# A change to a kernel

A Trainium2 kernel in Tile for eight cores. Each change is traced through the code before it is run; then its result is given, and at the end why.

## The inputs

From the reference program:

~~~python
kernel_name = 'mk_decoder_postln_d1_seqx_r4_93de76'
~~~

The reference program's inputs, by name, type and shape, before any split over the cores:

~~~text
x: bfloat16 [8, 256, 512]
ctx_2048: bfloat16 [8, 256, 512]
L0_attn_Wq: bfloat16 [512, 512]
L0_attn_Wk: bfloat16 [512, 512]
L0_attn_Wv: bfloat16 [512, 512]
L0_attn_Wo: bfloat16 [512, 512]
L0_attn_Wdown: bfloat16 [32, 32]
L0_attn_Wup: bfloat16 [32, 32]
L0_xattn_decay: bfloat16 [1, 16, 1]
L0_ffn_gate_cp: bfloat16 [8134]
L0_ffn_up_cp: bfloat16 [8134]
L0_ffn_down_cp: bfloat16 [8134]
~~~

## The kernel

This version passes the check below. Lines that stand in the diff are not repeated here, as marked.

~~~python
import numpy as np
import ml_dtypes
import concourse.bass as bass
from concourse import mybir
BF = mybir.dt.bfloat16
F32 = mybir.dt.float32
AF = mybir.ActivationFunctionType
OP = mybir.AluOpType
AX = mybir.AxisListType
GROUPS = [list(range(8))]
NC_PTS = 8134
N_W = 1 << 20
STEP = (NC_PTS - 1) / (N_W - 1)
EPS = 1e-5
SC = 2.0 ** -30
RCLAMP = 1e24 * SC
VMAX = float(np.finfo(np.float32).max) / 512 * SC * SC
PAD = 2 + 3 * NC_PTS + 16
def input_shard_spec():
# ... lines 20 to 25 stand in the diff
        0.5 * (-f + 2 * f * f - f ** 3),
        0.5 * (2 - 5 * f * f + 3 * f ** 3),
        0.5 * (f + 4 * f * f - 3 * f ** 3),
        0.5 * (-f * f + f ** 3),
    ])
def _base(r):
    return 1016 * r + (5 * r) // 8 - 2
def _spline_tables():
    p = np.arange(128.0)
    s = (p - 63.5) / 64
    basis = np.stack([s ** 0, s, 2 * s ** 2 - 1, 4 * s ** 3 - 3 * s])
    pinv = np.linalg.pinv(basis.T)
    q = np.arange(8192)
    t0 = 128 * q * STEP
    i0 = np.minimum(np.floor(t0).astype(int), NC_PTS - 2)
    d = t0 - i0
    u = d[None, :] + STEP * p[:, None]
    c0 = np.einsum("kp,jpq->jkq", pinv, _catmull(u))
    c1 = np.einsum("kp,jpq->jkq", pinv, _catmull(u - 1))
    seg0 = np.zeros((5, 4, 8192))
    seg1 = np.zeros((5, 4, 8192))
    seg0[:4] = c0
    seg1[1:] = c1
    high = u >= 1
    first = (d + STEP * 64 < 1) | (i0 >= NC_PTS - 2)
    high[:, i0 >= NC_PTS - 2] = False
    a = np.where(first, seg0, seg1)
    b = np.where(first, seg1 - seg0, seg0 - seg1)
    mask = np.where(first[None], high, ~high)
    table = np.zeros((8, 2, 2, 4, 8, 512), np.float32)
    for r in range(8):
        for half in range(2):
            qq = 1024 * r + 512 * half + np.arange(512)
            t = np.arange(512)
            start = _base(r) + 127 * (4 * half + t // 128) + t % 128
            for o in range(5):
                c = i0[qq] - 1 + o
                live = (np.abs(a[o][:, qq]).sum(0) + np.abs(b[o][:, qq]).sum(0)) > 0
                c = np.clip(c, 0, NC_PTS - 1)
                j = c - start
                assert np.all((j[live] >= 0) & (j[live] < 8)), (r, half, o)
                for kind, co in ((0, a), (1, b)):
                    for k in range(4):
                        tt = t[live]
                        np.add.at(table[r, half, kind, k], (j[live], tt), co[o, k, qq][live])
    table = table.reshape(8, 128, 512)
    lhs = np.zeros((2, 2, 4, 8, 128), np.float32)
# ... lines 73 to 79 stand in the diff
    x_d = ins["x"]
    ctx_d = ins["ctx_2048"]
    out = outs[0]
    table, basis, mask = _spline_tables()
# ... lines 84 to 163 stand in the diff
                    PE.matmul(T[:, half], lhsT=spl_l[lo:lo + 32, :], rhs=prod[lo:lo + 32, :],
                              start=True, stop=(kind == 1))
            tmp = sb.tile([128, 2, 512], BF, name="spl_tmp", bufs=2)
            DVE.tensor_tensor(out=tmp[:], in0=B[:], in1=msk[:].rearrange("p (h t) -> p h t", h=2), op=OP.mult)
            for half in range(2):
                PE.matmul(A[:, half], lhsT=ident, rhs=tmp[:, half], start=False, stop=True)
            fl = A[:].rearrange("p h t -> p (h t)")
# ... lines 171 to 324 stand in the diff
            DVE.bn_stats(out=st6[:], in_=src)
            DVE.bn_aggr(out=mv[:], in_=st6[:])
            return mv
        def rsqrt(src, name):
# ... lines 329 to 390 stand in the diff
~~~

## The check

Each version is built for the chip and then run in the instruction-level simulator with its race detector on. The run must end, and the outputs must be finite and agree with the reference within bounds. A version can fail by a data race, a semaphore race, a deadlock, NaN or inf, wrong values, a read of memory that it has not written, or a refusal by the build. The simulator fills memory that was never written with NaN and refuses most reads of bytes that still belong to an earlier tile. Tile gives a tile its slot at its first write; tiles of one tag take their slots in the order in which the code first writes them, while other ready work may be reordered; a deadlock over slots is found when the kernel is built. The race detector takes semaphore waits and drains, with what follows from them, as order. Queue order serves between TensorE's matmuls and transposes, except in the row-tile case below; on another engine it does not order a compute instruction's write after an earlier compute instruction's read, whatever the distance. It also counts as data races, when nothing orders them, two engines on one PSUM bank and 32-partition quadrant, reads included; two matmuls from different row tiles of one tiling mode into one bank and quadrant; and two Pool instructions in which different Q7 cores both read or both write the same 16 partitions, the cores being counted from each operand's start partition. A wait on an engine's compute instruction covers its earlier compute instructions. Most reads of SBUF or PSUM bytes last written under another tensor's name are refused, padding included.

## Change 1, to the kernel above

~~~diff
--- before.py
+++ after.py
@@ -20,6 +20,10 @@
     return {
         "x": (("core_a", "core_b", "hbm"), None, None),
         "ctx_2048": (("core_a", "core_b", "hbm"), None, None),
+        "L0_attn_Wq": (("core_a", "core_b"), "hbm"),
+        "L0_attn_Wk": (("core_a", "core_b"), "hbm"),
+        "L0_attn_Wv": (("core_a", "core_b"), "hbm"),
+        "L0_attn_Wo": (("core_a", "core_b"), "hbm"),
     }
 def _catmull(f):
     return np.stack([
@@ -73,7 +77,7 @@
     lhs[:] = basis[None, None, :, None, :]
     lhs = lhs.reshape(128, 128).astype(ml_dtypes.bfloat16)
     mask = mask.astype(np.float32).reshape(128, 8, 1024).transpose(1, 0, 2)
-    return table, lhs, np.ascontiguousarray(mask).astype(ml_dtypes.bfloat16)
+    return table.astype(ml_dtypes.bfloat16), lhs, np.ascontiguousarray(mask).astype(np.uint8)
 def kernel(tc, ins, outs):
     nc = tc.nc
     PE, DVE, ACT, POOL, SP = nc.tensor, nc.vector, nc.scalar, nc.gpsimd, nc.sync
@@ -84,80 +88,134 @@
     bf = ml_dtypes.bfloat16
     tab_d = nc.inline_tensor(table, name="spl_table")
     mask_d = nc.inline_tensor(mask, name="spl_mask")
-    cst = np.zeros((128, 8, 128), np.float32)
-    cst[:, 0] = np.eye(128)
-    cst[:, 1] = basis.astype(np.float32)
-    cst[:, 2] = np.kron(np.eye(4), np.ones((32, 32)))
-    cst[:, 3] = 1.0
-    cst[:32, 4] = np.tile(np.eye(32), (1, 4))
-    cst[:4, 5] = np.kron(np.eye(4), np.ones((1, 32)))
-    for m in range(3):
-        for h in range(2):
-            for j in range(8):
-                cst[32 * m + j, 6 + h, [64 * h + 8 * kk + j for kk in range(8)]] = 1.0
+    cst = np.zeros((128, 136), np.float32)
+    cst[:, :128] = np.eye(128)
+    cst[:, 128:132] = np.kron(np.eye(4), np.ones((32, 1)))
     cst_d = nc.inline_tensor(cst.astype(bf), name="consts")
+    bas = np.zeros((128, 320), np.float32)
+    bas[:, :128] = basis.astype(np.float32)
+    bas[:8, 128:192] = np.tile(np.eye(8), (1, 8))
+    bas[:4, 192:320] = np.kron(np.eye(4), np.ones((1, 32)))
+    bas_d = nc.inline_tensor(bas.astype(bf), name="spl_basis")
     pad_d = nc.dram_tensor("cp_pad", [PAD], BF)
-    pid = nc.gpsimd.partition_id()
-    scale = 1.0 / np.sqrt(32.0)
+    scale = float(1.0 / np.sqrt(32.0))
     from contextlib import ExitStack
     with ExitStack() as top:
         sb = top.enter_context(tc.tile_pool(name="sb", bufs=1))
-        ps_stack = ExitStack()
-        psA = ps_stack.enter_context(tc.tile_pool(name="psA", bufs=2, space=bass.MemoryType.PSUM))
-        psS = ps_stack.enter_context(tc.tile_pool(name="psS", bufs=1, space=bass.MemoryType.PSUM))
-        psT = ps_stack.enter_context(tc.tile_pool(name="psT", bufs=2, space=bass.MemoryType.PSUM))
+        psS = top.enter_context(tc.tile_pool(name="psS", bufs=3, space=bass.MemoryType.PSUM))
+        psA = top.enter_context(tc.tile_pool(name="psA", bufs=2, space=bass.MemoryType.PSUM))
+        def bank(shape, dt=F32):
+            return psA.tile(shape, dt, name="a", tag="a")
+        def two_banks(shape):
+            return psS.tile(shape, F32, name="s", tag="s")
+        def evac(eng, o, i):
+            if eng is ACT:
+                ACT.copy(out=o, in_=i)
+            else:
+                eng.tensor_copy(out=o, in_=i)
+        allQK = sb.tile([128, 8, 2, 2, 128], BF, name="allQK")
+        allVO = sb.tile([128, 8, 2, 2, 128], BF, name="allVO")
+        allGU = sb.tile([128, 8, 2, 1024], BF, name="allGU")
+        allD = sb.tile([128, 8, 1024], BF, name="allD")
+        every = [sb.tile([128, 8, 512], BF, name=f"every{t}") for t in range(2)]
+        cc = top.enter_context(tc.collective(
+            replica_groups=GROUPS, sems=6,
+            shared_outs=[allQK[:], allVO[:], allGU[:], allD[:], every[0][:], every[1][:]]))
+        wqk = sb.tile([128, 2, 256], BF, name="wqk")
+        wvo = sb.tile([128, 2, 256], BF, name="wvo")
+        c_sb = sb.tile([128, 136], BF, name="c_sb")
+        wds = sb.tile([128, 32], BF, name="wds")
+        wus = sb.tile([128, 32], BF, name="wus")
         x_sb = sb.tile([128, 2, 512], BF, name="x_sb")
+        ctx_sb = sb.tile([128, 2, 512], BF, name="ctx_sb")
+        b_sb = sb.tile([128, 320], BF, name="b_sb")
+        spl_l = b_sb[:, 0:128]
+        dec = sb.tile([4, 4], BF, name="dec")
+        cps = [ins[n] for n in ("L0_ffn_gate_cp", "L0_ffn_up_cp", "L0_ffn_down_cp")]
+        ident = c_sb[:, 0:128]
+        def stacked(w):
+            return bass.AP(w.tensor, w.offset, [[0, 4], [32, 32], [1, 32]])
+        wd_d, wu_d = ins["L0_attn_Wdown"], ins["L0_attn_Wup"]
+        SP.dma_start(out=wqk[:, 0], in_=ins["L0_attn_Wq"][:, :])
+        ACT.dma_start(out=c_sb[:], in_=cst_d[:])
+        SP.dma_start(out=wqk[:, 1], in_=ins["L0_attn_Wk"][:, :])
+        ACT.dma_start(out=wds[:], in_=stacked(wd_d[:, :]))
+        SP.dma_start(out=pad_d[2:2 + NC_PTS], in_=cps[0][:])
+        ACT.dma_start(out=pad_d[2 + NC_PTS:2 + 2 * NC_PTS], in_=cps[1][:])
+        SP.dma_start(out=wvo[:, 0], in_=ins["L0_attn_Wv"][:, :])
+        ACT.dma_start(out=wvo[:, 1], in_=ins["L0_attn_Wo"][:, :])
+        SP.dma_start(out=pad_d[2 + 2 * NC_PTS:2 + 3 * NC_PTS], in_=cps[2][:])
+        ACT.dma_start(out=wus[:], in_=stacked(wu_d[:, :]))
         SP.dma_start(out=x_sb[:], in_=x_d[0].rearrange("(t p) d -> p t d", p=128))
-        c_sb = sb.tile([128, 8, 128], BF, name="c_sb")
-        ACT.dma_start(out=c_sb[:], in_=cst_d[:])
-        ident, spl_l, bdm, ones = c_sb[:, 0], c_sb[:, 1], c_sb[:, 2], c_sb[:, 3]
-        cps = [ins[n] for n in ("L0_ffn_gate_cp", "L0_ffn_up_cp", "L0_ffn_down_cp")]
+        ACT.dma_start(out=b_sb[:], in_=bas_d[:])
+        with nc.allow_non_contiguous_dma(reason="16 elements"):
+            ACT.dma_start(out=dec[:], in_=ins["L0_xattn_decay"].rearrange("a (c h) b -> h (a c b)", h=4))
+        SP.dma_start(out=ctx_sb[:], in_=ctx_d[0].rearrange("(t p) d -> p t d", p=128))
         POOL.dma_start(out=pad_d[0:2], in_=cps[0][0:2])
         POOL.dma_start(out=pad_d[2 + 3 * NC_PTS:], in_=cps[0][0:PAD - 2 - 3 * NC_PTS])
-        for m in range(3):
-            POOL.dma_start(out=pad_d[2 + m * NC_PTS:2 + (m + 1) * NC_PTS], in_=cps[m][:])
-        wq_sb = sb.tile([128, 4, 512], BF, name="wq_sb")
-        SP.dma_start(out=wq_sb[:], in_=ins["L0_attn_Wq"].rearrange("(g p) d -> p g d", p=128))
-        wdu = sb.tile([32, 2, 32], BF, name="wdu")
-        ACT.dma_start(out=wdu[:, 0], in_=ins["L0_attn_Wdown"][:, :])
-        ACT.dma_start(out=wdu[:, 1], in_=ins["L0_attn_Wup"][:, :])
-        wk_sb = sb.tile([128, 4, 512], BF, name="wk_sb")
-        ACT.dma_start(out=wk_sb[:], in_=ins["L0_attn_Wk"].rearrange("(g p) d -> p g d", p=128))
-        tab = sb.tile([128, 512], F32, name="tab")
+        pid = POOL.partition_id()
+        tab = sb.tile([128, 512], BF, name="tab")
         POOL.dma_start(out=tab[:], in_=tab_d[bass.ds(pid, 1), :, :].rearrange("a p t -> (a p) t"))
-        msk = sb.tile([128, 1024], BF, name="msk")
+        msk = sb.tile([128, 1024], mybir.dt.uint8, name="msk")
         POOL.dma_start(out=msk[:], in_=mask_d[bass.ds(pid, 1), :, :].rearrange("a p t -> (a p) t"))
-        wv_sb = sb.tile([128, 4, 512], BF, name="wv_sb")
-        SP.dma_start(out=wv_sb[:], in_=ins["L0_attn_Wv"].rearrange("(g p) d -> p g d", p=128))
-        dec = sb.tile([4, 4], BF, name="dec")
-        with nc.allow_non_contiguous_dma(reason="16 elements"):
-            ACT.dma_start(out=dec[:], in_=ins["L0_xattn_decay"].rearrange("a (c h) b -> h (a c b)", h=4))
-        ctx_sb = sb.tile([128, 2, 512], BF, name="ctx_sb")
-        ACT.dma_start(out=ctx_sb[:], in_=ctx_d[0].rearrange("(t p) d -> p t d", p=128))
-        wo_sb = sb.tile([128, 4, 512], BF, name="wo_sb")
-        SP.dma_start(out=wo_sb[:], in_=ins["L0_attn_Wo"].rearrange("(g p) d -> p g d", p=128))
         base = pid * 1016 + (pid * 5) // 8
-        cpw = sb.tile([96, 1024], BF, name="cpw")
+        cpw = sb.tile([8, 3, 1024], BF, name="cpw")
         for m in range(3):
             src0 = pad_d[bass.ds(base + m * NC_PTS, 1)]
             POOL.dma_start(
-                out=cpw[32 * m:32 * m + 8, :].rearrange("j (b s) -> j b s", b=8),
+                out=cpw[:, m, :].rearrange("j (b s) -> j b s", b=8),
                 in_=bass.AP(src0.tensor, src0.offset, [[1, 8], [127, 8], [1, 128]]))
         mhalf = sb.tile([128, 1], F32, name="mhalf")
         DVE.memset(mhalf[:], -0.5)
-        negm = sb.tile([128, 4, 2, 128], BF, name="negm")
-        POOL.memset(negm[:], 0.0)
+        ones = sb.tile([128, 128], BF, name="ones")
+        DVE.memset(ones[:], 1.0)
+        negm = sb.tile([128, 2, 4, 128], BF, name="negm")
+        DVE.memset(negm[:], 0.0)
+        v_aug = sb.tile([128, 2, 16, 33], BF, name="v_aug")
+        DVE.memset(v_aug[:, :, :, 32:33], 1.0)
+        def block_diag(src, name):
+            o = sb.tile([128, 128], BF, name=name)
+            DVE.tensor_tensor(out=o[:].rearrange("p (b r) -> p b r", b=4),
+                              in0=src[:].rearrange("p (o r) -> p o r", o=1).to_broadcast([128, 4, 32]),
+                              in1=c_sb[:, 128:132].rearrange("p (b o) -> p b o", o=1).to_broadcast([128, 4, 32]), op=OP.mult)
+            return o
+        def fold(w, rhs, dst, eng):
+            pw = bank([128, 2, 2, 128])
+            for c in range(2):
+                for i in range(2):
+                    PE.matmul(pw[:, c, i], lhsT=w[:, i, 128 * c:128 * c + 128], rhs=rhs[i], start=True, stop=True)
+            evac(eng, dst[:], pw[:])
+        bdq = block_diag(wds, "bdq")
+        mineQK = sb.tile([128, 2, 2, 128], BF, name="mineQK")
+        fold(wqk, (bdq[:], bdq[:]), mineQK, DVE)
+        cc.remote_dma_broadcast_einops(allQK[:], mineQK[:], remote_sem=cc.sems[0], repeat="R p c i o -> S p R c i o")
+        cc.wait_inc(cc.sems[0], 16, acquire=[allQK[:]])
+        bdu = block_diag(wus, "bdu")
+        bdv = sb.tile([128, 128], BF, name="bdv")
+        bdqT = sb.tile([128, 128], BF, name="bdqT")
+        pt = bank([128, 128], BF)
+        PE.transpose(pt[:], bdq[:], ident)
+        ACT.copy(out=bdqT[:], in_=pt[:])
+        pt = bank([128, 128])
+        PE.matmul(pt[:], lhsT=bdqT[:], rhs=bdu[:], start=True, stop=True)
+        ACT.copy(out=bdv[:], in_=pt[:])
+        mineVO = sb.tile([128, 2, 2, 128], BF, name="mineVO")
+        fold(wvo, (bdv[:], ident), mineVO, ACT)
+        cc.remote_dma_broadcast_einops(allVO[:], mineVO[:], remote_sem=cc.sems[1], repeat="R p c i o -> S p R c i o")
+        cc.wait_inc(cc.sems[1], 16, acquire=[allVO[:]])
+        def across(W, c, i):
+            return W[:].rearrange("p (oc h) c i o -> p oc h c i o", h=2)[:, :, c // 2, c % 2, i]
         mineW = sb.tile([128, 3, 1024], BF, name="mineW")
-        prods = []
+        rep = b_sb[0:8, 128:192]
         def spline(m):
-            prod = sb.tile([128, 512], BF, name=f"prod{m}")
-            pr = psA.tile([128, 512], F32, name="a", tag="a")
+            prod = sb.tile([128, 512], BF, name="prod", bufs=2)
+            pr = bank([128, 512])
             for h in range(2):
-                PE.matmul(pr[:], lhsT=c_sb[32 * m:32 * m + 8, 6 + h], rhs=cpw[32 * m:32 * m + 8, 512 * h:512 * h + 512],
-                          start=(h == 0), stop=(h == 1))
+                PE.matmul(pr[64 * h:64 * h + 64], lhsT=rep, rhs=cpw[:, m, 512 * h:512 * h + 512], start=True, stop=True,
+                          tile_position=(0, 64 * h), skip_group_check=True)
             DVE.tensor_tensor(out=prod[:], in0=pr[:], in1=tab[:], op=OP.mult)
-            A = psT.tile([128, 2, 512], F32, name="st", tag="st")
-            B = psT.tile([128, 2, 512], F32, name="st", tag="st")
+            A = two_banks([128, 2, 512])
+            B = two_banks([128, 2, 512])
             for half in range(2):
                 for kind, T in ((0, A), (1, B)):
                     lo = 64 * half + 32 * kind
@@ -171,154 +229,105 @@
             w = 4 if m < 2 else 16
             ACT.copy(out=mineW[:, m].rearrange("p (c i) -> p c i", c=w),
                      in_=fl.rearrange("p (i c) -> p c i", c=w))
-        def transposeX(src, dst):
-            pt = psA.tile([128, 4, 256], BF, name="a", tag="a")
+        def transposed(src):
+            pt = bank([128, 4, 256], BF)
             for t in range(2):
                 for c in range(4):
                     PE.transpose(pt[:, c, 128 * t:128 * t + 128], src[:, t, 128 * c:128 * c + 128], ident)
             return pt
         xT = sb.tile([128, 4, 256], BF, name="xT")
-        pt = transposeX(x_sb, xT)
-        DVE.tensor_copy(out=xT[:], in_=pt[:])
-        pbt = psA.tile([128, 2, 128], F32, name="a", tag="a")
-        sel = c_sb[0:32, 4]
-        wdb = wdu[:, 0:1].to_broadcast([32, 4, 32])
-        wub = wdu[:, 1:2].to_broadcast([32, 4, 32])
-        wdc = sb.tile([32, 2, 4, 32], BF, name="wdc")
-        DVE.tensor_copy(out=wdc[:, 0], in_=wdb)
-        DVE.tensor_copy(out=wdc[:, 1], in_=wub)
-        PE.matmul(pbt[:, 0], lhsT=wdc[:, 0].rearrange("d i r -> d (i r)"), rhs=sel, start=True, stop=True)
-        PE.matmul(pbt[:, 1], lhsT=sel, rhs=wdc[:, 1].rearrange("d i r -> d (i r)"), start=True, stop=True)
-        wbd = sb.tile([128, 2, 128], BF, name="wbd")
-        for i in range(2):
-            DVE.tensor_tensor(out=wbd[:, i], in0=pbt[:, i], in1=bdm, op=OP.mult)
-        wdT = wbd[:, 0]
-        pbk = psA.tile([128, 2, 128], F32, name="a", tag="a")
-        PE.matmul(pbk[:, 0], lhsT=wdT, rhs=wdT, start=True, stop=True)
-        PE.matmul(pbk[:, 1], lhsT=wdT, rhs=wbd[:, 1], start=True, stop=True)
-        bd = sb.tile([128, 2, 128], BF, name="bd")
-        DVE.tensor_copy(out=bd[:], in_=pbk[:])
-        def foldT(w, g, rhs, dst, eng):
-            pw = psA.tile([128, 4, 128], F32, name="a", tag="a")
-            for c in range(4):
-                PE.matmul(pw[:, c], lhsT=w[:, g, 128 * c:128 * c + 128], rhs=rhs, start=True, stop=True)
-            o = dst[:, :, 128 * g:128 * g + 128]
-            if eng is ACT:
-                ACT.copy(out=o, in_=pw[:])
-            else:
-                DVE.tensor_copy(out=o, in_=pw[:])
-        wqT = sb.tile([128, 4, 512], BF, name="wqT")
-        wkT = sb.tile([128, 4, 512], BF, name="wkT")
-        wvT = sb.tile([128, 4, 512], BF, name="wvT")
-        woT = sb.tile([128, 4, 512], BF, name="woT")
-        qT = sb.tile([128, 4, 256], BF, name="qT")
-        kT = sb.tile([128, 4, 256], BF, name="kT")
-        v_sb = sb.tile([128, 2, 512], BF, name="v_sb")
-        nmT = sb.tile([128, 4, 256], BF, name="nmT")
-        yT = sb.tile([128, 4, 256], BF, name="yT")
-        def proj(g):
-            foldT(wq_sb, g, ident, wqT, ACT)
-            foldT(wk_sb, g, bd[:, 0], wkT, DVE)
-            for wT, dst, eng in ((wqT, qT, ACT), (wkT, kT, DVE)):
-                pp = psA.tile([128, 256], F32, name="a", tag="a")
-                for c in range(4):
-                    PE.matmul(pp[:], lhsT=wT[:, c, 128 * g:128 * g + 128], rhs=xT[:, c, :], start=(c == 0), stop=(c == 3))
-                if eng is ACT:
-                    ACT.copy(out=dst[:, g], in_=pp[:])
-                else:
-                    DVE.tensor_copy(out=dst[:, g], in_=pp[:])
-        def scores_max(g):
-            for a in range(2):
-                s = psS.tile([128, 2, 512], F32, name="s", tag="s")
-                for hl in range(2):
-                    lo = 32 * (2 * a + hl)
-                    for t in range(2):
-                        PE.matmul(s[:, hl, 256 * t:256 * t + 256], lhsT=qT[lo:lo + 32, g, 128 * t:128 * t + 128],
-                                  rhs=kT[lo:lo + 32, g, :], start=True, stop=True)
-                nm = negm[:, g].rearrange("p t (h r) -> p h t r", h=4)[:, 2 * a:2 * a + 2, :, 0]
-                DVE.tensor_reduce(out=nm, in_=s[:].rearrange("p h (t k) -> p h t k", t=2), axis=AX.X, op=OP.max, negate=True)
-            pn = psA.tile([128, 2, 128], BF, name="a", tag="a")
-            for t in range(2):
-                PE.transpose(pn[:, t], negm[:, g, t, :], ident)
-            DVE.tensor_copy(out=nmT[:, g], in_=pn[:].rearrange("p t q -> p (t q)"))
-        def vproj():
-            for t in range(2):
-                pv = psA.tile([128, 512], F32, name="a", tag="a")
-                for c in range(4):
-                    PE.matmul(pv[:], lhsT=xT[:, c, 128 * t:128 * t + 128], rhs=wvT[:, c, :], start=(c == 0), stop=(c == 3))
-                ACT.copy(out=v_sb[:, t], in_=pv[:])
-        def attend(g):
-            P = sb.tile([128, 4, 2, 256], BF, name="P", bufs=2)
-            for a in range(2):
-                st = psT.tile([128, 2, 512], F32, name="st", tag="st")
-                for hl in range(2):
-                    lo = 32 * (2 * a + hl)
-                    for kt in range(2):
-                        o = st[:, hl, 256 * kt:256 * kt + 256]
-                        PE.matmul(o, lhsT=kT[lo:lo + 32, g, 128 * kt:128 * kt + 128], rhs=qT[lo:lo + 32, g, :], start=True, stop=False)
-                        PE.matmul(o, lhsT=ones[lo:lo + 32, :], rhs=nmT[lo:lo + 32, g, :], start=False, stop=True)
-                ACT.activation(out=P[:, 2 * a:2 * a + 2].rearrange("p h k q -> p h (k q)"), in_=st[:], func=AF.Exp, scale=float(scale))
-            y = psA.tile([128, 2, 256], F32, name="a", tag="a")
-            for w in range(2):
-                for kt in range(2):
-                    for hh in range(4):
-                        lo = 32 * hh
-                        l = v_sb[:, kt, 128 * g + lo:128 * g + lo + 32] if w == 0 else ones[:, 0:32]
-                        PE.matmul(y[lo:lo + 32, w], lhsT=l, rhs=P[:, hh, kt, :], start=(kt == 0), stop=(kt == 1),
-                                  tile_position=(0, lo), skip_group_check=True)
-            rc = sb.tile([128, 256], F32, name="rc", bufs=2)
-            DVE.reciprocal(out=rc[:], in_=y[:, 1])
-            DVE.tensor_tensor(out=yT[:, g], in0=y[:, 0], in1=rc[:], op=OP.mult)
-        proj(0)
-        scores_max(0)
-        for g in range(4):
-            foldT(wv_sb, g, bd[:, 1], wvT, ACT)
-        vproj()
+        pt = transposed(x_sb)
+        DVE.tensor_copy(out=xT[:, 0:2], in_=pt[:, 0:2])
+        ACT.copy(out=xT[:, 2:4], in_=pt[:, 2:4])
         for m in range(2):
             spline(m)
-        for g in range(4):
-            if g < 3:
-                proj(g + 1)
-                scores_max(g + 1)
-            attend(g)
-            if g == 0:
-                spline(2)
+        cc.remote_dma_broadcast_einops(allGU[:], mineW[:, 0:2], remote_sem=cc.sems[2], repeat="R p m f -> S p R m f")
+        cc.wait_inc(cc.sems[2], 16, acquire=[allGU[:]])
         kv = sb.tile([128, 4, 256], F32, name="kv")
         rT = sb.tile([128, 4, 256], BF, name="rT")
-        pt = transposeX(ctx_sb, None)
-        ACT.activation(out=kv[:], in_=pt[:], func=AF.Square, scale=float(np.sqrt(SC)))
+        rC = sb.tile([128, 4, 256], BF, name="rC")
+        r1 = sb.tile([128, 2, 512], F32, name="r1")
         decf = sb.tile([128, 4], F32, name="decf")
-        pdec = psA.tile([128, 4], F32, name="a", tag="a")
-        PE.matmul(pdec[:], lhsT=c_sb[0:4, 5], rhs=dec[:], start=True, stop=True)
-        DVE.tensor_copy(out=decf[:], in_=pdec[:])
-        for c in range(4):
+        def scan_in():
+            pt = transposed(ctx_sb)
+            ACT.activation(out=kv[:], in_=pt[:], func=AF.Square, scale=float(np.sqrt(SC)))
+            pdec = bank([128, 4])
+            PE.matmul(pdec[:], lhsT=b_sb[0:4, 192:320], rhs=dec[:], start=True, stop=True)
+            DVE.tensor_copy(out=decf[:], in_=pdec[:])
+        def scan(c):
             DVE.tensor_tensor_scan(out=rT[:, c], data0=decf[:, c:c + 1].to_broadcast([128, 256]), data1=kv[:, c], initial=0.0,
                                    op0=OP.mult, op1=OP.add)
-        rC = sb.tile([128, 4, 256], BF, name="rC")
-        POOL.tensor_scalar(out=rC[:], in0=rT[:], scalar1=-RCLAMP, scalar2=RCLAMP, op0=OP.max, op1=OP.min)
-        r1 = sb.tile([128, 2, 512], F32, name="r1")
-        for t in range(2):
-            pr = psA.tile([128, 512], BF, name="a", tag="a")
+        def scan_out():
+            DVE.tensor_scalar(out=rC[:], in0=rT[:], scalar1=-RCLAMP, scalar2=RCLAMP, op0=OP.max, op1=OP.min)
+            for t in range(2):
+                pr = bank([128, 512], BF)
+                for c in range(4):
+                    PE.transpose(pr[:, 128 * c:128 * c + 128], rC[:, c, 128 * t:128 * t + 128], ident)
+                ACT.activation(out=r1[:, t], in_=pr[:], func=AF.Copy, bias=SC)
+        scan_in()
+        qk = sb.tile([128, 4, 2, 256], BF, name="qk")
+        nmT = sb.tile([128, 8, 128], BF, name="nmT")
+        yN = sb.tile([128, 2, 512], BF, name="yN")
+        yT = sb.tile([128, 4, 256], BF, name="yT")
+        def proj(g, eng):
+            pp = bank([128, 2, 256])
+            for i in range(2):
+                for c in range(4):
+                    PE.matmul(pp[:, i], lhsT=allQK[:, 2 * g + c // 2, c % 2, i], rhs=xT[:, c, :],
+                              start=(c == 0), stop=(c == 3))
+            evac(eng, qk[:, g], pp[:])
+        def vproj(t, eng):
+            pv = bank([128, 512])
             for c in range(4):
-                PE.transpose(pr[:, 128 * c:128 * c + 128], rC[:, c, 128 * t:128 * t + 128], ident)
-            ACT.activation(out=r1[:, t], in_=pr[:], func=AF.Copy, bias=SC)
-        for g in range(4):
-            foldT(wo_sb, 0, ident, woT, ACT) if False else None
-        for oc in range(4):
-            pw = psA.tile([128, 4, 128], F32, name="a", tag="a")
-            for g in range(4):
-                PE.matmul(pw[:, g], lhsT=wo_sb[:, oc, 128 * g:128 * g + 128], rhs=ident, start=True, stop=True)
-            ACT.copy(out=woT[:, :, 128 * oc:128 * oc + 128], in_=pw[:])
-        allGU = sb.tile([128, 8, 2, 1024], BF, name="allGU")
-        allD = sb.tile([128, 8, 1024], BF, name="allD")
-        with tc.collective(replica_groups=GROUPS, shared_outs=[allGU[:], allD[:]], sems=2) as cc:
-            s0, s1 = cc.sems
-            cc.remote_dma_broadcast_einops(allGU[:], mineW[:, 0:2], remote_sem=s0, repeat="R p m f -> S p R m f")
-            cc.remote_dma_broadcast_einops(allD[:], mineW[:, 2], remote_sem=s1, repeat="R p f -> S p R f")
-            cc.wait_inc(s0, 16, acquire=[allGU[:]])
-            cc.wait_inc(s1, 16, acquire=[allD[:]])
+                PE.matmul(pv[:].rearrange("p (r o) -> p r o", r=4), lhsT=xT[:, c, 128 * t:128 * t + 128],
+                          rhs=across(allVO, c, 0), start=(c == 0), stop=(c == 3))
+            evac(eng, v_aug[:, t, :, 0:32], pv[:].rearrange("p (h e) -> p h e", h=16))
+        def slot(T, h):
+            return T[:].rearrange("p (b s) n -> p b s n", b=2)[:, h % 2, h // 2]
+        def scores_max(i):
+            t, g = divmod(i, 4)
+            s = two_banks([128, 4, 256])
+            for h in range(4):
+                lo = 32 * h
+                PE.matmul(slot(s, h), lhsT=qk[lo:lo + 32, g, 0, 128 * t:128 * t + 128], rhs=qk[lo:lo + 32, g, 1, :],
+                          start=True, stop=True)
+            nm = negm[:, t, g].rearrange("p (s b r) -> p b s r", s=2, b=2)[:, :, :, 0]
+            DVE.tensor_reduce(out=nm, in_=s[:].rearrange("p (b s) n -> p b s n", b=2), axis=AX.X, op=OP.max, negate=True)
+            pn = bank([128, 128], BF)
+            PE.transpose(pn[:], negm[:, t, g], ident)
+            DVE.tensor_copy(out=nmT[:, i], in_=pn[:])
+        Ps = {}
+        def probs(i):
+            t, g = divmod(i, 4)
+            st = two_banks([128, 4, 256])
+            for h in range(4):
+                lo = 32 * h
+                for kt in range(2):
+                    o = slot(st, h)[:, 128 * kt:128 * kt + 128]
+                    PE.matmul(o, lhsT=qk[lo:lo + 32, g, 1, 128 * kt:128 * kt + 128], rhs=qk[lo:lo + 32, g, 0, 128 * t:128 * t + 128],
+                              start=True, stop=False)
+                    PE.matmul(o, lhsT=ones[lo:lo + 32, :], rhs=nmT[lo:lo + 32, i, :], start=False, stop=True)
+            P = sb.tile([128, 4, 256], BF, name="P", bufs=3)
+            ACT.activation(out=P[:], in_=st[:], func=AF.Exp, scale=scale)
+            Ps[i] = P
+        def values(t, gp):
+            y = bank([128, 8, 33])
+            for hh in range(8):
+                i, h = 4 * t + 2 * gp + hh // 4, hh % 4
+                P = slot(Ps[i], h)
+                for kt in range(2):
+                    PE.matmul(y[:, hh], lhsT=P[:, 128 * kt:128 * kt + 128], rhs=v_aug[:, kt, 8 * gp + hh, :],
+                              start=(kt == 0), stop=(kt == 1))
+            rc = sb.tile([128, 8, 1], F32, name="rc", bufs=2)
+            DVE.reciprocal(out=rc[:], in_=y[:, :, 32:33])
+            DVE.tensor_tensor(out=yN[:, t, 256 * gp:256 * gp + 256].rearrange("p (h e) -> p h e", h=8), in0=y[:, :, 0:32],
+                              in1=rc[:].to_broadcast([128, 8, 32]), op=OP.mult)
+            py = bank([128, 2, 128], BF)
+            for j in range(2):
+                PE.transpose(py[:, j], yN[:, t, 256 * gp + 128 * j:256 * gp + 128 * j + 128], ident)
+            ACT.copy(out=yT[:, 2 * gp:2 * gp + 2, 128 * t:128 * t + 128], in_=py[:])
         x2 = sb.tile([128, 2, 512], BF, name="x2")
-        x2T = sb.tile([128, 4, 256], BF, name="x2T")
+        x2T = sb.tile([128, 2, 4, 128], BF, name="x2T")
         def ln_stats(src, name):
             st6 = sb.tile([128, 6], F32, name=name + "s6", bufs=2)
             mv = sb.tile([128, 2], F32, name=name + "mv", bufs=2)
@@ -329,62 +338,93 @@
             rs = sb.tile([128, 1], F32, name=name, bufs=2)
             POOL.tensor_tensor(out=rs[:], in0=src, in1=mhalf[:], op=OP.pow)
             return rs
-        for t in range(2):
-            po = psA.tile([128, 512], F32, name="a", tag="a")
+        def norm12(t):
+            po = bank([128, 512])
             PE.matmul(po[:], lhsT=ident, rhs=x_sb[:, t], start=True, stop=False)
             for g in range(4):
-                PE.matmul(po[:], lhsT=yT[:, g, 128 * t:128 * t + 128], rhs=woT[:, g, :], start=False, stop=(g == 3))
+                PE.matmul(po[:].rearrange("p (r o) -> p r o", r=4), lhsT=yT[:, g, 128 * t:128 * t + 128],
+                          rhs=across(allVO, g, 1), start=False, stop=(g == 3))
             mv1 = ln_stats(po[:], "l1")
-            gt = sb.tile([128, 512], F32, name="gt", bufs=2)
+            gt = sb.tile([128, 512], BF, name="gt", bufs=2)
             DVE.scalar_tensor_tensor(out=gt[:], in0=po[:], scalar=mv1[:, 0:1], in1=r1[:, t], op0=OP.subtract, op1=OP.mult)
+            e1 = sb.tile([128, 4], F32, name="e1", bufs=2)
+            DVE.tensor_scalar(out=e1[:, 0:1], in0=mv1[:, 1:2], scalar1=EPS, scalar2=EPS * SC * SC, op0=OP.add, op1=OP.mult)
+            DVE.tensor_scalar(out=e1[:, 1:2], in0=mv1[:, 1:2], scalar1=EPS, scalar2=VMAX, op0=OP.add, op1=OP.mult)
             mv2 = ln_stats(gt[:], "l2")
-            e1 = sb.tile([128, 3], F32, name="e1", bufs=2)
-            DVE.tensor_scalar(out=e1[:, 0:1], in0=mv1[:, 1:2], scalar1=EPS, scalar2=VMAX, op0=OP.add, op1=OP.mult)
-            DVE.scalar_tensor_tensor(out=e1[:, 2:3], in0=e1[:, 0:1], scalar=EPS * SC * SC / VMAX, in1=mv2[:, 1:2], op0=OP.mult, op1=OP.add)
-            DVE.tensor_tensor(out=e1[:, 1:2], in0=mv2[:, 1:2], in1=e1[:, 0:1], op=OP.is_le)
+            DVE.tensor_tensor(out=e1[:, 2:3], in0=mv2[:, 1:2], in1=e1[:, 0:1], op=OP.add)
             rs = rsqrt(e1[:, 2:3], "rs2")
-            DVE.tensor_tensor(out=rs[:], in0=rs[:], in1=e1[:, 1:2], op=OP.mult)
-            DVE.tensor_scalar(out=x2[:, t], in0=gt[:], scalar1=mv2[:, 0:1], scalar2=rs[:], op0=OP.subtract, op1=OP.mult)
-            pt = psA.tile([128, 4, 128], BF, name="a", tag="a")
+            DVE.tensor_tensor(out=e1[:, 3:4], in0=mv2[:, 1:2], in1=e1[:, 1:2], op=OP.is_le)
+            rm = sb.tile([128, 1], F32, name="rm", bufs=2)
+            DVE.tensor_tensor(out=rm[:], in0=rs[:], in1=e1[:, 3:4], op=OP.mult)
+            DVE.tensor_scalar(out=x2[:, t], in0=gt[:], scalar1=mv2[:, 0:1], scalar2=rm[:], op0=OP.subtract, op1=OP.mult)
+            pt = bank([128, 4, 128], BF)
             for c in range(4):
                 PE.transpose(pt[:, c], x2[:, t, 128 * c:128 * c + 128], ident)
-            ACT.copy(out=x2T[:, :, 128 * t:128 * t + 128], in_=pt[:])
-        ps_stack.close()
-        psG = top.enter_context(tc.tile_pool(name="psG", bufs=3, space=bass.MemoryType.PSUM))
-        psD = top.enter_context(tc.tile_pool(name="psD", bufs=1, space=bass.MemoryType.PSUM))
-        pd = [psD.tile([128, 512], F32, name=f"pd{t}") for t in range(2)]
-        for t in range(2):
-            PE.matmul(pd[t][:], lhsT=ident, rhs=x2[:, t], start=True, stop=False)
-        inter = sb.tile([128, 16, 256], BF, name="inter")
-        def down(ic):
-            for t in range(2):
+            ACT.copy(out=x2T[:, t], in_=pt[:])
+        inter = [sb.tile([128, 16, 128], BF, name=f"inter{t}") for t in range(2)]
+        fin = [sb.tile([128, 512], BF, name=f"fin{t}") for t in range(2)]
+        def gate_up(t, q4):
+            gu = two_banks([128, 2, 4, 128])
+            for j in range(4):
+                ic = 4 * q4 + j
+                for m in range(2):
+                    W = allGU[:, ic // 2, m].rearrange("p (c i) -> p c i", c=4)
+                    for c in range(4):
+                        PE.matmul(gu[:, m, j], lhsT=W[:, c, 128 * (ic % 2):128 * (ic % 2) + 128], rhs=x2T[:, t, c, :],
+                                  start=(c == 0), stop=(c == 3))
+            si = sb.tile([128, 4, 128], BF, name="si", bufs=3)
+            ACT.activation(out=si[:], in_=gu[:, 0], func=AF.Silu)
+            DVE.tensor_tensor(out=inter[t][:, 4 * q4:4 * q4 + 4], in0=gu[:, 1], in1=si[:], op=OP.mult)
+        def down(pd, t, q4):
+            for ic in range(4 * q4, 4 * q4 + 4):
                 rhs = allD[:].rearrange("p r (c h) -> p r c h", c=16)[:, :, ic, :]
-                PE.matmul(pd[t][:].rearrange("p (r h) -> p r h", r=8), lhsT=inter[:, ic, 128 * t:128 * t + 128], rhs=rhs, start=False, stop=(ic == 15))
-        for ic in range(16):
-            gu = psG.tile([128, 2, 256], F32, name="gu", tag="gu")
-            for m in range(2):
-                W = allGU[:, ic // 2, m].rearrange("p (c i) -> p c i", c=4)
-                for c in range(4):
-                    PE.matmul(gu[:, m], lhsT=W[:, c, 128 * (ic % 2):128 * (ic % 2) + 128], rhs=x2T[:, c, :], start=(c == 0), stop=(c == 3))
-            si = sb.tile([128, 256], BF, name="si", bufs=3)
-            ACT.activation(out=si[:], in_=gu[:, 0], func=AF.Silu)
-            DVE.tensor_tensor(out=inter[:, ic], in0=gu[:, 1], in1=si[:], op=OP.mult)
-            if ic >= 8:
-                down(ic - 8)
-        for ic in range(8, 16):
-            down(ic)
-        fin = [sb.tile([128, 512], BF, name=f"fin{t}") for t in range(2)]
-        every = [sb.tile([128, 8, 512], BF, name=f"every{t}") for t in range(2)]
-        for t in range(2):
-            mv = ln_stats(pd[t][:], "l3")
+                PE.matmul(pd[:].rearrange("p (r h) -> p r h", r=8), lhsT=inter[t][:, ic], rhs=rhs, start=False, stop=(ic == 15))
+        def ffn(t):
+            gate_up(t, 0)
+            gate_up(t, 1)
+            pd = bank([128, 512])
+            PE.matmul(pd[:], lhsT=ident, rhs=x2[:, t], start=True, stop=False)
+            down(pd, t, 0)
+            gate_up(t, 2)
+            down(pd, t, 1)
+            gate_up(t, 3)
+            down(pd, t, 2)
+            down(pd, t, 3)
+            return pd
+        def finish(t, pd):
+            mv = ln_stats(pd[:], "l3")
             e3 = sb.tile([128, 1], F32, name="e3", bufs=2)
             DVE.tensor_scalar(out=e3[:], in0=mv[:, 1:2], scalar1=EPS, scalar2=None, op0=OP.add)
             rs = rsqrt(e3[:], "rs3")
-            DVE.tensor_scalar(out=fin[t][:], in0=pd[t][:], scalar1=mv[:, 0:1], scalar2=rs[:], op0=OP.subtract, op1=OP.mult)
-        with tc.collective(replica_groups=GROUPS, shared_outs=[every[0][:], every[1][:]], sems=2) as cc:
-            for t in range(2):
-                cc.remote_dma_broadcast_einops(every[t][:], fin[t][:], remote_sem=cc.sems[t], repeat="R p f -> S p R f")
-            for t in range(2):
-                cc.wait_inc(cc.sems[t], 16, acquire=[every[t][:]])
-        for t in range(2):
+            DVE.tensor_scalar(out=fin[t][:], in0=pd[:], scalar1=mv[:, 0:1], scalar2=rs[:], op0=OP.subtract, op1=OP.mult)
+            cc.remote_dma_broadcast_einops(every[t][:], fin[t][:], remote_sem=cc.sems[4 + t], repeat="R p f -> S p R f")
+            cc.wait_inc(cc.sems[4 + t], 16, acquire=[every[t][:]])
             SP.dma_start(out=out[:, 128 * t:128 * t + 128, :].rearrange("b p d -> p b d"), in_=every[t][:])
+        for g in range(4):
+            proj(g, ACT if g % 2 else DVE)
+            if g == 0:
+                scores_max(0)
+        vproj(0, ACT)
+        vproj(1, ACT)
+        for i in range(8):
+            if i + 1 < 8:
+                scores_max(i + 1)
+            probs(i)
+            if i % 2:
+                values(i // 4, i % 4 // 2)
+            if i == 0:
+                spline(2)
+                cc.remote_dma_broadcast_einops(allD[:], mineW[:, 2], remote_sem=cc.sems[3], repeat="R p f -> S p R f")
+                cc.wait_inc(cc.sems[3], 16, acquire=[allD[:]])
+            if i in (1, 2):
+                scan(2 * i - 2)
+                scan(2 * i - 1)
+            if i == 3:
+                scan_out()
+            if i == 5:
+                norm12(0)
+        norm12(1)
+        pd = ffn(0)
+        finish(0, pd)
+        pd = ffn(1)
+        finish(1, pd)
~~~

### Trace

1. The diff in order.
 - `input_shard_spec`: four attention weights are sharded to [128, 256] per core.
 - `_spline_tables`: the table becomes bf16 and the mask uint8.
 - Constants: `cst` is [128, 136]; new `bas` is [128, 320].
 - Pools: psS has bufs=3 (tag "s", two banks each) and psA bufs=2 (tag "a").
 - One collective with six semaphores covers `allQK`, `allVO`, `allGU`, `allD` and `every`.
 - Loads: `wds` and `wus` use a zero-step source; `cpw` is [8, 3, 1024].
 - Weights are folded locally and then broadcast.
 - `spline`: `pr` is filled by two column tiles.
 - Attention: `scores_max`, `probs` and `values` are rewritten, with `slot` choosing the place of a head.
 - Normalisation, the FFN and the finish now run per half t.

2. Shards. `(("core_a", "core_b"), "hbm")` cuts a 512 by 512 weight by 4 and by 2, giving 128 by 256, which fits `wqk[:, 0]`. Core R = 2·rowblock + colhalf. `proj` reads `allQK[:, 2 * g + c // 2, c % 2, i]`: for g = 0, c = 3 that is core 1, chunk 1, and for g = 3, c = 0 core 6, chunk 0. Both agree with the fold, which puts the input column on the partition. The index closes.

3. Is the low-rank algebra kept? Before, `bd[:, 0]` was the product of Wdown and its transpose, on the k side only. Now q and k are both folded with `bdq`, so the dot product is q·Wd·Wdᵀ·k, the same number. For V, `bdv` is `bdqT` transposed times `bdu`, which is Wd·Wup blockwise. It closes.

4. PSUM space: psS takes 3 × 2 banks and psA 2 × 1, so 8 of 8. The widest "a" tile, [128, 4, 256] bf16, is 2048 bytes; `y` is 8 × 33 × 4 = 1056 bytes. Each fits one bank.

5. Slots: could `pd` starve psA? `pd` of `ffn(0)` takes one of two "a" slots, and no other "a" tile is written before `finish(0, pd)`. `ffn(1)` takes the other. In `spline`, A and B take two of three "s" slots and depend on no third one. No cycle appears.

6. Spline inputs. `rep = b_sb[0:8, 128:192]` has a one at row j, column 8kk + j. The two matmuls write `pr[0:64]` and `pr[64:128]` at tile positions (0, 0) and (0, 64): the same row tile, different column tiles, disjoint quadrants. Then `spl_l[lo:lo + 32]` with lo = 0, 32, 64, 96 goes to A bank 0, B bank 0, A bank 1, B bank 1, so each row tile has a bank to itself. The later `ident` matmul into A uses all rows and follows B's vector read, hence B's matmuls; A's half 1 matmul sits ahead of B's last one. It closes.

7. `scores_max`, first trip i = 0: t = 0, g = 0. `s` is [128, 4, 256] F32, 4096 bytes, two banks. `slot` does `rearrange("p (b s) n -> p b s n", b=2)[:, h % 2, h // 2]`.
 - h = 0: b = 0, s = 0, bytes 0 to 1023, bank 0, lo = 0.
 - h = 1: b = 1, s = 0, bytes 2048 to 3071, bank 1, lo = 32.
 - h = 2: b = 0, s = 1, bytes 1024 to 2047, bank 0, lo = 64.
 - h = 3: b = 1, s = 1, bytes 3072 to 4095, bank 1, lo = 96.
 The operands `qk[lo:lo + 32, ...]` make K = 32, so the row tile is lo; each output covers all 128 partitions.

8. Are h = 0 and h = 2 ordered? They write one bank and all four quadrants from row tiles 0 and 64 of one tiling mode. Between them in the loop stands only h = 1, another row tile with another bank, and no vector or scalar access of `s`. The Trainium skill's PSUM page says different row tiles may not access one bank at the same time and leaves the ordering to software. Tile gives two TensorE instructions queue order only, which does not suffice across row tiles. Disjoint columns do not help, because the conflict is by bank and quadrant.

9. Did the replaced code have this shape? It wrote `s[:, hl, ...]` with lo = 32(2a + hl) and a fresh tile per a. Each bank received one row tile, and the next pair followed the reduction through the slot release. The diff drops that split: now one tile serves four heads with one reduction after all four. So the separation went with the removed `for a in range(2)` loop.

10. Middle trip i = 3 (t = 0, g = 3) and last i = 7 (t = 1, g = 3): `slot` does not depend on i, so h = 0 and 2 meet in one bank, and h = 1 and 3 in the other.

11. `probs` repeats it. For h = 0 two kt passes write bank 0 from row tile 0, each with a `ones[lo:lo + 32, :]` accumulation; h = 2 then writes bank 0 from row tile 64. Its `start=True` clears written-bits for the whole bank, but h = 0's groups are closed by then in issue order, so values are not the first concern. The row-tile pair is again unordered.

12. Remaining places. `values` uses K = 128, one row position. `transposed` is read by DVE and ACT in one bank; Tile serialises a same-bank pair within a tensor. `v_aug` column 32 is set by `DVE.memset` and columns 0 to 31 by `vproj`, so all 33 are written before use. `negm` is zeroed before its transpose. The mask is read as uint8 by a vector instruction whose only PSUM input is B, which is allowed. The rank-3 source `stacked(...)` against the 2-D `wds[:]` names equal counts, 4096 elements; the printed lines do not show a builder check on it, so it stays a small doubt.

13. `allGU`, `allD` and the others are acquired by their own semaphore to 16, one per transfer, so no wait can be met by another's increments.

14. Weighing: the conflict of steps 7 to 11 is present on every trip of two functions and depends on no engine timing of others, since both matmuls stand on one queue two places apart. The source shape in step 12 is only a doubt. The forecast is a data race report, two row tiles in one PSUM bank, first in `scores_max(0)`.

Verdict before the run: it fails with a data race (chance of passing: 8 in 100).

### Result

The version failed with a data race.

~~~text
concourse.bass_interp.WorkerRaceCondition: Worker process crashed during simulation: 1 (exit code 1), 2 (exit code 1), 3 (exit code 1), 4 (exit code 1), 5 (exit code 1), 6 (exit code 1), 7 (exit code 1), 8 (exit code 1)
Worker 1 raised bass_rust.PsumBankConflict: PSUM bank conflict (core 0): PE WRITE(s_270) and the earlier PE WRITE(s_270) both use PSUM bank 0, partitions 0-31, and nothing orders them: the earlier instruction is PE instruction #104 and engine PE is only synchronized with PE instructions through #102. PSUM collision: two Tensor Engine matmuls from different row tiles (stationary operands at SBUF partitions 0 and 64, tiling mode 32x128) write the same PSUM bank quadrant (partitions 0-127 and 0-127) without ordering. The PE array runs different row tiles of one tiling mode concurrently; on trn2 t [cut]
Prior Instruction I-271 :  PE Matmult wait:S[Activation_88]>=6 out=[dt.float32@s_270_set:[[1024, 128], [1, 256]]] in=[dt.bfloat16@qk_250_set+256:[[2048, 32], [1, 256]], dt.bfloat16@qk_250_set:[[2048, 32], [1, 128]]] start_tensor_calc=True stop_tensor_calc=True tile_size=(32, 128) tile_position=(0, 0) ldweights=False  layer=timed_kernel
Current Instruction I-273 :  PE Matmult out=[dt.float32@s_270_set+256:[[1024, 128], [1, 256]]] in=[dt.bfloat16@qk_250_set+131328:[[2048, 32], [1, 256]], dt.bfloat16@qk_250_set+131072:[[2048, 32], [1, 128]]] start_tensor_calc=True stop_tensor_calc=True tile_size=(32, 128) tile_position=(64, 0) ldweights=False  layer=timed_kernel
Prior Instruction Traceback:
File "kernel.py", line 406, in kernel
scores_max(0)
File "kernel.py", line 292, in scores_max
PE.matmul(slot(s, h), lhsT=qk[lo:lo + 32, g, 0, 128 * t:128 * t + 128], rhs=qk[lo:lo + 32, g, 1, :],
~~~

## Trying a fix

Step 8 found this: instructions I-271 and I-273 are h = 0 and h = 2 of `scores_max(0)`, from row tiles 0 and 64 into bank 0 of `s_270`. Step 11 names the twin in `probs`. A repair must give each bank one row tile until its reader finishes.

~~~diff
--- before.py
+++ after.py
@@ -287,11 +287,12 @@
         def scores_max(i):
             t, g = divmod(i, 4)
-            s = two_banks([128, 4, 256])
-            for h in range(4):
-                lo = 32 * h
-                PE.matmul(slot(s, h), lhsT=qk[lo:lo + 32, g, 0, 128 * t:128 * t + 128], rhs=qk[lo:lo + 32, g, 1, :],
-                          start=True, stop=True)
-            nm = negm[:, t, g].rearrange("p (s b r) -> p b s r", s=2, b=2)[:, :, :, 0]
-            DVE.tensor_reduce(out=nm, in_=s[:].rearrange("p (b s) n -> p b s n", b=2), axis=AX.X, op=OP.max, negate=True)
+            for a in range(2):
+                s = two_banks([128, 2, 512])
+                for hl in range(2):
+                    lo = 32 * (2 * a + hl)
+                    PE.matmul(s[:, hl, 0:256], lhsT=qk[lo:lo + 32, g, 0, 128 * t:128 * t + 128], rhs=qk[lo:lo + 32, g, 1, :],
+                              start=True, stop=True)
+                nm = negm[:, t, g].rearrange("p (h r) -> p h r", h=4)[:, 2 * a:2 * a + 2, 0]
+                DVE.tensor_reduce(out=nm, in_=s[:, :, 0:256], axis=AX.X, op=OP.max, negate=True)
             pn = bank([128, 128], BF)
             PE.transpose(pn[:], negm[:, t, g], ident)
@@ -300,14 +301,15 @@
         def probs(i):
             t, g = divmod(i, 4)
-            st = two_banks([128, 4, 256])
-            for h in range(4):
-                lo = 32 * h
-                for kt in range(2):
-                    o = slot(st, h)[:, 128 * kt:128 * kt + 128]
-                    PE.matmul(o, lhsT=qk[lo:lo + 32, g, 1, 128 * kt:128 * kt + 128], rhs=qk[lo:lo + 32, g, 0, 128 * t:128 * t + 128],
-                              start=True, stop=False)
-                    PE.matmul(o, lhsT=ones[lo:lo + 32, :], rhs=nmT[lo:lo + 32, i, :], start=False, stop=True)
             P = sb.tile([128, 4, 256], BF, name="P", bufs=3)
-            ACT.activation(out=P[:], in_=st[:], func=AF.Exp, scale=scale)
+            for a in range(2):
+                st = two_banks([128, 2, 512])
+                for hl in range(2):
+                    lo = 32 * (2 * a + hl)
+                    for kt in range(2):
+                        o = st[:, hl, 128 * kt:128 * kt + 128]
+                        PE.matmul(o, lhsT=qk[lo:lo + 32, g, 1, 128 * kt:128 * kt + 128], rhs=qk[lo:lo + 32, g, 0, 128 * t:128 * t + 128],
+                                  start=True, stop=False)
+                        PE.matmul(o, lhsT=ones[lo:lo + 32, :], rhs=nmT[lo:lo + 32, i, :], start=False, stop=True)
+                ACT.activation(out=P[:].rearrange("p (b s) n -> p b s n", b=2)[:, :, a], in_=st[:, :, 0:256], func=AF.Exp, scale=scale)
             Ps[i] = P
         def values(t, gp):
~~~

Each pair of heads now has its own two-bank tile, one row tile per bank. A reused slot waits for its reduction or activation, which follows the earlier matmuls. psS stays at six banks, and no pair holds a slot while waiting for another. Head h keeps its place in `negm` and in `P`, so `values` reads as before. What remains is a later fault in the wide change, such as the loads through `pad_d` or the broadcasts. Chance of passing: 76 in 100.

The patched version passed the check.

The pass confirms that pairing the heads in `scores_max` and `probs` removes the conflict, and the check finds no second fault behind it. The try says that a repair must give each bank one row tile until its reader finishes. That is one way: any order other than the TensorE queue between the two matmuls would also serve. Neither hunk was run alone, and the patched version was not run on a chip. The patch cures the fault. It gives up the single reduction and the single activation over four heads, and leaves columns 256 to 511 of each bank of those tiles unused.

## Why change 1 failed

The Trainium skill's PSUM page gives the rule: row tiles of one tiling mode may not write one bank and quadrant at the same time, and software has to order them. Before the change, `for a in range(2)` took a fresh tile for each pair of heads, so each bank held one row tile until its reader was done.

A run on the chip would be at fault too: the page records error 1004 for such matmuls of at least 4 fp32 columns. These have 256 in `scores_max` and 128 in `probs`.

The trace in hindsight. The forecast was right, and by the real cause. Steps 7 and 8 decided it, and both hold: the byte ranges, the row tiles and queue order alone. In step 14, "two places apart" fits only `scores_max`: in `probs` the last matmul of h = 0 and the first of h = 2 are five places apart. The distance does not matter, since the queue does not order them at any distance.

The pair in `probs` (step 11) and the pair of heads 1 and 3 (step 10) have the same shape, but the run stops at the first pair, so the message does not show them. The patched version has neither.

The doubt of step 12 over the rank-3 `stacked(...)` source is settled: the failing version built and ran as far as `scores_max(0)`, and the patched version, which keeps that source, passed.

To carry over. When a change packs matmuls from several row tiles, such as several heads' K = 32 matmuls, into one PSUM tile, list the bank, the output quadrants and the operand start partition of each. Two row tiles of one tiling mode that write one bank and quadrant need an ordering other than the TensorE queue, even at disjoint columns.
